# A change to a kernel

A Trainium2 kernel in raw Bass. Each change is traced through the code before it is run; then its result is given, and at the end why.

## The inputs

From the reference program:

~~~python
kernel_name = 'mk_perceiver_d1_seqx_r8_78c792'
~~~

The reference program's inputs, by name, type and shape:

~~~text
x: float32 [16, 64, 512]
ctx_4096: float32 [16, 128, 512]
L0_xattn_Wq: float32 [4096, 512]
L0_xattn_Wk: float32 [1024, 512]
L0_xattn_Wv: float32 [1024, 512]
L0_xattn_Wd: float32 [512, 4096]
L0_attn_Wq: float32 [512, 512]
L0_attn_bq: float32 [512]
L0_attn_Wk: float32 [512, 512]
L0_attn_bk: float32 [512]
L0_attn_Wv: float32 [512, 512]
L0_attn_bv: float32 [512]
L0_attn_Wo: float32 [512, 512]
L0_attn_bo: float32 [512]
L0_ffn_W_base: float32 [512, 512]
L0_ffn_b_base: float32 [512]
L0_ffn_W_gate: float32 [8, 512]
L0_ffn_W_thr: float32 [1, 512]
L0_ffn_b_thr: float32 [1]
L0_ffn_A: float32 [8, 16, 512]
L0_ffn_B: float32 [8, 512, 16]
~~~

## The kernel

This version passes the check below. Parts that the changes do not touch are left out, as marked.

~~~python
from contextlib import ExitStack
import concourse.bass as bass
from concourse import mybir
F32 = mybir.dt.float32
F32R = mybir.dt.float32r
ALU = mybir.AluOpType
ACT = mybir.ActivationFunctionType
AXX = mybir.AxisListType.X
P = 128
B, S, D = 16, 64, 512
KT = D // P
TOK = B * S
NT = TOK // P
HALF = TOK // 2
HB = B // 2
DH = 128
NKV = 8
REP = 4
# ... lines 19 to 24 left out
X_SCALE = float(DH) ** -0.5
# ... lines 26 to 28 left out
ST = 3
# ... lines 30 to 47 left out
def build(nc, x, ctxT, w_k, w_v, w_q, w_d, w_s, w_o, w_b, w_ag, w_eb, consts, bias_cols, bias_rows, b_thr,
          kscr, vscr, out):
    es = ExitStack()
    with es:
# ... lines 52 to 79 left out
        wdh = sb(xs, "wdh", [P, REP, D], F32R)
        wdl = sb(xs, "wdl", [P, REP, D], F32R)
        w7 = [sb(xs, f"w7{i}", [P, 2, 7 * 256], F32R) for i in range(2)]
        qr = sb(xs, "qr", [P, B, REP, S])
        kr = sb(xs, "kr", [P, B, S])
        cq = [sb(xs, f"cq{i}", [P, HALF]) for i in range(2)]
        u2 = sb(xs, "u2", [P, HALF])
        pc = sb(xs, "pc", [P, HALF])
        xt = sb(xs, "xt", [P, KT, TOK], F32R)
        ch = sb(xs, "ch", [P, 2, 8, P], F32R)
        cl = sb(xs, "cl", [P, 2, 8, P], F32R)
        vv = sb(xs, "vv", [P, HB, DH])
        pt = [sb(xs, f"pt{i}", [P, 512]) for i in range(2)]
# ... lines 93 to 128 left out
        kb[0] = sb(ss, "kb0", [P, HB, 2, S])
        qm[0] = sb(ss, "qm0", [P, HB, 2, S])
        vts = sb(ss, "vts", [P, HALF])
        vc[0] = sb(ss, "vc0", [P, HB, 2, 64])
        kb[1] = sb(ss, "kb1", [P, HB, 2, S])
        qm[1] = sb(ss, "qm1", [P, HB, 2, S])
# ... lines 135 to 142 left out
        osel = [sb(ss, f"osel{i}", [P, 2 * S]) for i in range(2)]
# ... lines 144 to 169 left out
        pj, sc, tp, pv = pb("pj"), pb("sc"), pb("tp"), pb("pv")
# ... lines 171 to 185 left out
        phi, plo_p, plo_d = sem("phi"), sem("plo_p"), sem("plo_d")
        kproj, vproj, vcp = sem("kproj"), sem("vproj"), sem("vcp")
        ln_cp, tdone, x7hi = sem("ln_cp"), sem("tdone"), sem("x7hi")
        x_done = sem("x_done")
        wsum, whi, wlo = sem("wsum"), sem("whi"), sem("wlo")
        stp, cadd, pcp = sem("stp"), sem("cadd"), sem("pcp")
        t1_done, swp, sin_done, rope = sem("t1_done"), sem("swp"), sem("sin_done"), sem("rope")
        wd_hi, wd_lo = sem("wd_hi"), sem("wd_lo")
        tp_t, tp_c = sem("tp_t"), sem("tp_c")
        scored, masked, maxed, subbed = sem("scored"), sem("masked"), sem("maxed"), sem("subbed")
        exped, summed, recd, normed = sem("exped"), sem("summed"), sem("recd"), sem("normed")
        pv_t, pv_hi, pv_lo = sem("pv_t"), sem("pv_hi"), sem("pv_lo")
        outx = sem("outx")
        lhi, llo = sem("lhi"), sem("llo")
        ln_hi, ln2_lo, ln3_lo = sem("ln_hi"), sem("ln2_lo"), sem("ln3_lo")
        proj, pj_act = sem("proj"), sem("pj_act")
        zeroed, bq_done = sem("zeroed"), sem("bq_done")
        vt_t, vc_done = sem("vt_t"), sem("vc_done")
        pt_t, pt_done = sem("pt_t"), sem("pt_done")
        spv, ssel, ssel1 = sem("spv"), sem("ssel"), sem("ssel1")
        o_hi, o_lo = sem("o_hi"), sem("o_lo")
        xbo, outp, sadd = sem("xbo"), sem("outp"), sem("sadd")
        hg_t, hg_c, gate, gexp, hw_done = sem("hg_t"), sem("hg_c"), sem("gate"), sem("gexp"), sem("hw_done")
        hw_t, hw_hi, hw_lo = sem("hw_t"), sem("hw_hi"), sem("hw_lo")
        fin_t, fin = sem("fin_t"), sem("fin")
        ident = cst[:, C_ID:C_ID + P]
        def rep(ap, n):
            return ap.unsqueeze(1).to_broadcast([ap.shape[0], n, S])
        def per_group(ap, n):
# ... lines 215 to 221 stand in the diff
        N_SS = SCH * NSU
        XD0 = 7
# ... lines 224 to 231 stand in the diff
        x7src = [xblock(0, 0), xblock(1, 0), xblock(1, 1), xblock(0, 0), xblock(1, 1), xblock(0, 1), xblock(1, 0)]
        def x7b(i, hl):
            if i >= 5:
                kh, h = (((1, 1), (0, 1)), ((0, 0), (1, 0)))[i - 5][hl]
                return xt[:, 2 * kh:2 * kh + 2, h * HALF:(h + 1) * HALF]
            return x7[:, i, hl, :].rearrange("p (k t) -> p k t", k=2)
        def q_out(p, k):
            r, h = RES[k]
            return qr[:, h * HB:(h + 1) * HB, 2 * p + r, :]
        def bs(ap):
            return ap.rearrange("p (b s) -> p b s", s=S)
        late = []
        for t in range(KT):
            late.append((w_s[t, :, 0:1024], ws[t][:, 0, :, 0:256], ws[t][:, 1, :, 0:256], 256))
            late.append((w_s[t, :, 1024:1536], ws[t][:, 0, :, 256:384], ws[t][:, 1, :, 256:384], 128))
        for i in range(2):
            late.append((w_o[:, i * 1024:(i + 1) * 1024], woh[:, 2 * i:2 * i + 2, :], wol[:, 2 * i:2 * i + 2, :], D))
        N_SELF = len(late)
        for i in range(2):
            late.append((w_b[:, i * 1024:(i + 1) * 1024], wbh[:, 2 * i:2 * i + 2, :], wbl[:, 2 * i:2 * i + 2, :], D))
        late.append((w_eb, weh[:, :].unsqueeze(1), wel[:, :].unsqueeze(1), D))
        LATE_AT = {4: 1, 5: 4, 6: 8, 7: 10, 8: 16, 9: 20}
        BIAS_AT = (6, 7, 11, 12, 14, 15, 18, 19)
        OUT_AT = N_SS - 6
        OUT_SHARE, OUT_STEP = 8, 4
        def late_raw(i):
            width = late[i][3]
            n = late[i][1].shape[1]
            return raw2[i % 2][:, 0:n * width].rearrange("p (k c) -> p k c", k=n)
        def ln_bank(n):
            if n < NT:
                return sc[:, n % 2, :]
            t, b = (((sc, 0), (sc, 1), (pv, 0), (pv, 1)), ((pv, 0), (pv, 1), (tp, 1), (tp, 0)),
                    ((sc, 0), (sc, 1), (tp, 0), (tp, 1)), ((tp, 0), (tp, 1), (tp, 0), (tp, 1)))[n // 4 - 2][n % 4]
# ... lines 266 to 270 left out
        def fin_bank(i):
            return (pj, pv, tp)[i // 2 % 3][:, i % 2, :]
# ... lines 273 to 275 left out
        t1f, swf = t1 + [pt[0], t1x], sw + swx
        block = es.enter_context(nc.Block())
        @block.sync
        def _(sp):
# ... lines 280 to 299 left out
            def load_vv(g, h):
                sp.dma_start(vv[:, 4 * h:4 * h + 4, :], vscr[g, :, 4 * h:4 * h + 4, :]).then_inc(s_vv[h], 16)
# ... lines 302 to 398 left out
        def _(pool):
# ... lines 400 to 409 left out
            def rope_sin(par, n):
                pool.wait_ge(swp, n + 1)
                pool.tensor_tensor(bs(sw[par][:, :]), bs(sw[par][:, :]), rep(cst[:, C_SIN:C_SIN + S], HB),
# ... lines 413 to 443 left out
            def first_sin(i):
                pool.wait_ge(swp, Q0 + i + 1)
                pool.tensor_tensor(bs(swf[i % 4][:, :]), bs(swf[i % 4][:, :]), rep(cst[:, C_SIN:C_SIN + S], HB),
# ... lines 447 to 462 left out
            def head(g, n, more, first=False):
# ... lines 464 to 469 left out
                for p in range(2):
                    for k in range(4):
                        rope_sin(k % 2, ri(2 * n + p, k))
                        if more or p == 0 or k < 2:
# ... lines 474 to 477 left out
                    if more:
# ... lines 479 to 553 left out
        def _(act):
            def hi(src, dst, s):
                act.activation(dst, src, ACT.Copy).then_inc(s, 1)
# ... lines 557 to 565 left out
            def swap(par, src):
                act.activation(sw[par][0:64, :], src[64:128, :], ACT.Copy)
                act.activation(sw[par][64:128, :], src[0:64, :], ACT.Copy).then_inc(swp, 1)
# ... lines 569 to 573 left out
            def ln_copy(n):
                act.wait_ge(ln_t, n + 1)
                act.activation(cT[:, :, n * P:(n + 1) * P], ln_bank(n).rearrange("p (k t) -> p k t", k=KT),
                               ACT.Copy).then_inc(ln_cp, 1)
            def v_copy(vi):
# ... lines 579 to 581 left out
                act.activation(vst[vi % 2][:, :], pv[:, vi % 2, :], ACT.Copy).then_inc(vcp, 1)
            def block_hi(i):
# ... lines 584 to 589 left out
                if i >= 5:
                    act.wait_ge(x_done, 5)
# ... lines 592 to 597 left out
            def part_copy(dst, n, bank):
                act.wait_ge(stp, n)
                act.activation(dst[:, :], bank, ACT.Copy).then_inc(pcp, 1)
# ... lines 601 to 636 left out
            def swap_q(par, n, k, src, ready):
# ... lines 638 to 642 left out
                swap(par, src)
            def first_swap(i, src, ready=None, was=0):
# ... lines 645 to 649 left out
                act.activation(swf[i % 4][0:64, :], src[64:128, :], ACT.Copy)
                act.activation(swf[i % 4][64:128, :], src[0:64, :], ACT.Copy).then_inc(swp, 1)
            part_copy(pc, 1, A_BANK)
            for i in range(2):
                act.wait_ge(s_ks[i], 16 * NKT // 2)
            block_hi(5)
            part_copy(pcb, 3, B_BANK)
            first_swap(0, C_BANK)
            block_hi(6)
            first_swap(1, T_BANK)
            part_copy(u2, 5, A_BANK)
            part_copy(u2b, 6, B_BANK)
            part_copy(pc, 7, C_BANK)
            part_copy(pcb, 8, T_BANK)
            first_swap(2, cq[0], 3)
            first_swap(3, cq[1], 4)
            first_swap(4, A_BANK, None, 1)
            first_swap(5, B_BANK, None, 2)
            w7_hi(2, 0, raw8, 13)
            v_copy(12)
            first_swap(6, C_BANK, None, 3)
            v_copy(13)
            first_swap(7, T_BANK, None, 4)
            v_copy(14)
            v_copy(15)
            w7_hi(3, 1, raw8, 14)
            def exp(n, c, scale):
                act.wait_ge(subbed, n + 1)
                act.activation(sm4[c][:, :], sm4[c][:, :], ACT.Exp, scale=scale).then_inc(exped, 1)
# ... lines 679 to 687 stand in the diff
            def head(g, n, more, first=False):
                q = 4 * g
                def turn(p, k):
                    swap_q(k % 2, ri(2 * n + p, k), k, (C_BANK, cq[p], A_BANK, C_BANK)[k], 6 * n + 3 * p + 2)
                if first:
                    part_copy(pc, 14 * n + 1, A_BANK)
                exp(q, 0, X_SCALE)
                if not first:
                    part_copy(pc, 14 * n + 1, A_BANK)
                exp(q + 1, 1, X_SCALE)
# ... lines 698 to 724 stand in the diff
                else:
                    act.wait_ge(stp, 14 * n + 7)
                    wdhi(g + 1, 0, wd7h)
                    wdhi(g + 1, 1, wd7h)
                turn(1, 0)
# ... lines 730 to 747 stand in the diff
                head(g, g + 1, True)
            head(NKV - 2, NKV - 1, False)
            def late_hi(i):
                act.wait_ge(s_l[i % 2], 16 * (i // 2 + 1))
                act.activation(late[i][1], late_raw(i), ACT.Copy).then_inc(lhi, 1)
            def ln_hi_tile(n, also=None):
                i = n % NT
                act.wait_ge(ln_t, n + 1)
                src = ln_bank(n).rearrange("p (k t) -> p k t", k=KT)
                if also is not None:
                    act.activation(also[:, :, i * P:(i + 1) * P], src, ACT.Copy)
                hi(src, xh[:, :, i * P:(i + 1) * P], ln_hi)
            def k_tile(v):
                t, h = UNITS[v]
                act.wait_ge(proj, ST * v + 1)
                src = bs(pj[:, (ST * v) % 2, :])
                for j in range(4):
                    r = slice(32 * j, 32 * j + 32)
                    last = act.activation(kb[v % 2][r, :, j % 2, :], src[r], ACT.Identity, bias=bcol[r, 1, t:t + 1])
                last.then_inc(pj_act, 1)
            def q_tile(v):
                t, h = UNITS[v]
                act.wait_ge(proj, ST * v + 2)
                src = bs(pj[:, (ST * v + 1) % 2, :])
                for par in range(2):
                    last = act.activation(qm[v % 2][:, :, par, :], src, ACT.Identity,
                                          bias=bqm[:, par, t:t + 1], scale=cst[:, C_PAR + par:C_PAR + par + 1])
                last.then_inc(pj_act, 1)
            def v_tile(v):
                act.wait_ge(proj, ST * v + 3)
                act.activation(vts[:, :], pj[:, (ST * v + 2) % 2, :], ACT.Copy).then_inc(pj_act, 1)
            def pt_copy(n):
                act.wait_ge(pt_t, n + 1)
                act.activation(pts[n % 2][:, :], tp[:, n % 2, :], ACT.Copy).then_inc(pt_done, 1)
            def vc_copy(v):
                act.wait_ge(vt_t, v + 1)
                src = tp[:, 0, :].rearrange("p (b t j d) -> p b t j d", b=4, t=2, j=2)
                dst = vc[v % 2][:, :, :, :].rearrange("p (b o) t c -> p b o t c", o=2)
                for j in range(2):
                    for odd in range(2):
                        last = act.activation(dst[64 * j:64 * j + 64, :, odd, :, 32 * j:32 * j + 32],
                                              src[64 * odd:64 * odd + 64, :, :, j, :], ACT.Copy)
# ... lines 790 to 795 left out
            exp(q, 0, X_SCALE)
            exp(q + 1, 1, X_SCALE)
            p_copy(q, 0)
            c_hi(q, 0)
            exp(q + 2, 2, X_SCALE)
            p_copy(q + 1, 1)
            exp(q + 3, 3, X_SCALE)
# ... lines 803 to 805 left out
            for par in range(2):
                act.activation(bqm[:, par, :], bcol[:, 0, :], ACT.Copy,
                               scale=cst[:, C_PAR + par:C_PAR + par + 1]).then_inc(bq_done, 1)
            c_hi(q + 1, 1)
            p_copy(q + 2, 2)
            late_hi(2)
            p_copy(q + 3, 3)
            late_hi(3)
            c_hi(q + 2, 2)
            c_hi(q + 3, 3)
# ... lines 816 to 824 left out
            exp(N_SM, 0, S_SCALE)
            exp(N_SM + 1, 1, S_SCALE)
# ... lines 827 to 830 left out
            for n in range(N_SS):
                v, c = n // SCH, n % SCH
                if n % 2 == 0:
                    pt_copy(n)
                    pt_copy(n + 1)
                    if n + 2 < N_SS:
                        exp(N_SM + n + 2, (n + 2) % 4, S_SCALE)
                        exp(N_SM + n + 3, (n + 3) % 4, S_SCALE)
# ... lines 839 to 861 left out
            for i in range(2):
                act.wait_ge(hw_t, i + 1)
                hi(sc[:, i, :], hth[:, i * 512:(i + 1) * 512], hw_hi)
        @block.vector
        def _(dve):
# ... lines 867 to 913 left out
            def ln_half(first):
                ln_apply(first)
                for n in range(first + 1, first + 4):
                    ln_apply(n)
                    ln_lo(n - 1)
                ln_lo(first + 3)
# ... lines 920 to 929 left out
            def t1_mul(par, n, src):
                dve.wait_ge(rope, n - 1)
                dve.tensor_tensor(bs(t1[par][:, :]), bs(src), rep(cst[:, C_COS:C_COS + S], HB),
                                  ALU.mult).then_inc(t1_done, 1)
            def t1_k(ki):
# ... lines 935 to 937 left out
                dve.tensor_tensor(bs(t1[ki % 2][:, :]), bs(k_bank[ki % 4]), rep(cst[:, C_COS:C_COS + S], HB),
                                  ALU.mult).then_inc(t1_done, 1)
            def block_lo(i):
                dve.wait_ge(x7hi, i + 1)
                dve.tensor_tensor(x7b(i, 1), x7src[i], x7b(i, 0).bitcast(F32), ALU.subtract).then_inc(x_done, 1)
# ... lines 943 to 962 left out
            def first_t1(i, src, was=0):
                dve.wait_ge(rope, Q0 + was)
                dve.tensor_tensor(bs(t1f[i % 4][:, :]), bs(src), rep(cst[:, C_COS:C_COS + S], HB),
# ... lines 966 to 971 left out
            def c_add(products, copies, bank, copy, o=None):
                dve.wait_ge(stp, products)
                dve.wait_ge(pcp, copies)
                dve.tensor_tensor(bank if o is None else o[:, :], bank, copy[:, :], ALU.add).then_inc(cadd, 1)
# ... lines 976 to 1015 left out
            A2, C2 = B_BANK, T_BANK
            for p, (c, copy) in enumerate(((C_BANK, pc), (C2, pcb))):
# ... lines 1018 to 1022 left out
            for p, (a, copy) in enumerate(((A_BANK, pc), (A2, pcb))):
# ... lines 1024 to 1026 left out
            for p, a in enumerate((A_BANK, A2)):
                dve.wait_ge(stp, 11 + p)
                first_t1(4 + p, a, 1 + p)
            c_add(13, 3, C_BANK, u2)
            w7_lo(2, 0, 0)
            dve.wait_ge(cadd, 5)
            first_t1(6, C_BANK, 3)
            w7_lo(2, 0, 1)
            first_add(4, 4)
            first_add(5, 5)
            c_add(14, 4, C2, u2b)
            dve.wait_ge(cadd, 6)
            first_t1(7, C2, 4)
            first_add(6, 6)
            first_add(7, 7)
            w7_sum(3)
            def mask_max(n, c):
                s3 = bs(sm4[c][:, :])
                dve.wait_ge(scored, n + 1)
                dve.tensor_tensor(s3, bs(sc[:, c % 2, :]), mask3, ALU.add).then_inc(masked, 1)
                dve.wait_ge(masked, n + 1)
                dve.tensor_reduce(mx[:, c, :], s3, AXX, ALU.max).then_inc(maxed, 1)
            def mask_max_s(n):
                c = n % 4
                dve.wait_ge(scored, N_SM + n // 2 * 2 + 2)
                dve.tensor_tensor(sm4[c][:, :].rearrange("p (a n s) -> p a n s", a=2, s=S),
                                  sc[:, :, n % 2 * 256:n % 2 * 256 + 256].rearrange("p a (n s) -> p a n s", s=S), mask4,
                                  ALU.add).then_inc(masked, 1)
                dve.wait_ge(masked, N_SM + n + 1)
                dve.tensor_reduce(mx[:, c, :], bs(sm4[c][:, :]), AXX, ALU.max).then_inc(maxed, 1)
            def sum_rec(n, c):
                dve.wait_ge(exped, n + 1)
# ... lines 1059 to 1067 stand in the diff
                c = slice(2 * i, 2 * i + 2)
                dve.tensor_tensor(lo[:, c].rearrange("p k c -> p (k c)"), rawd[i][:, :],
                                  h[:, c].rearrange("p k c -> p (k c)").bitcast(F32), ALU.subtract).then_inc(wd_lo, 1)
            def out_add(g, j, banks=O_BANK):
                dve.wait_ge(outx, 8 * g + j + 1)
                dve.tensor_tensor(X[:, j, :], X[:, j, :], banks[j], ALU.add).then_inc(x_done, 1)
            def head(g, n, more, first=False):
                q = 4 * g
                def c_mix(p, k):
                    m = 2 * n + p
                    if k == 0:
                        c_add(7 * m + 2, 3 * m + 1, C_BANK, pc)
                    elif k == 1:
                        dve.wait_ge(swp, ri(m, 0) + 1)
                        c_add(7 * m + 5, 3 * m + 3, A_BANK, pc, cq[p])
                    else:
                        c_add(7 * m + 7, 3 * m + 2, C_BANK, u2)
                def t1_q(p, k):
                    m = 2 * n + p
                    if k == 2:
                        dve.wait_ge(stp, 7 * m + 6)
                        t1_mul(0, ri(m, 2), A_BANK)
                    else:
                        dve.wait_ge(cadd, 3 * m + (0, 1, 0, 2)[k] + 1)
                        t1_mul(k % 2, ri(m, k), cq[p][:, :] if k == 1 else C_BANK)
                mask_max(q, 0)
                mask_max(q + 1, 1)
                sum_rec(q, 0)
                c_mix(0, 0)
                if first:
                    t1_q(0, 0)
                    sum_rec(q + 1, 1)
                    w7_lo(3, 1, 0)
                    w7_lo(3, 1, 1)
                    for i in range(2):
                        dve.wait_ge(s_vs[i], 16 * NVT // 2)
                else:
                    sum_rec(q + 1, 1)
                    t1_q(0, 0)
                mask_max(q + 2, 2)
                mask_max(q + 3, 3)
                if not first:
                    wd_split(g, 0, wdh, wdl)
                c_mix(0, 1)
                t1_q(0, 1)
                if first:
                    wd_split(g, 0, wdh, wdl)
                c_lo(q, 0)
                wd_split(g, 1, wdh, wdl)
# ... lines 1117 to 1124 stand in the diff
                if more:
                    w7_sum(2 * n + 2)
                else:
                    wd_split(g + 1, 0, wd7h, wd7l)
                c_mix(1, 0)
                t1_q(1, 0)
                out_add(g, 2)
                out_add(g, 3)
                c_mix(1, 1)
                t1_q(1, 1)
                c_lo(q + 2, 2)
# ... lines 1136 to 1146 stand in the diff
                    out_add(g, 5)
                    out_add(g, 6)
                    out_add(g, 7)
            head(0, 1, True, True)
            with dve.Fori(1, NKV - 2) as g:
                head(g, g + 1, True)
            head(NKV - 2, NKV - 1, False)
            def out_stats(i):
                dve.wait_ge(x_done, XD0 + 8 * (NKV - 1) + i + 1)
                ln_stats(i)
            q, g = 4 * (NKV - 1), NKV - 1
            dve.wait_ge(stp, 7 * N_PAIR)
            wd_split(g, 1, wd7h, wd7l)
            mask_max(q, 0)
            mask_max(q + 1, 1)
            sum_rec(q, 0)
            sum_rec(q + 1, 1)
# ... lines 1164 to 1170 stand in the diff
            out_add(g - 1, 7)
            c_lo(q + 1, 1)
            out_add(g, 0, O7_BANK)
            out_stats(0)
            out_add(g, 1, O7_BANK)
            out_stats(1)
            c_lo(q + 2, 2)
            out_add(g, 2, O7_BANK)
            out_stats(2)
            out_add(g, 3, O7_BANK)
            out_stats(3)
            ln_eps(0)
            c_lo(q + 3, 3)
            ln_apply(NT)
            ln_apply(NT + 1)
            out_add(g, 4, O7_BANK)
            ln_apply(NT + 2)
            ln_apply(NT + 3)
            out_add(g, 5, O7_BANK)
            for n in range(NT, NT + 4):
                ln_lo(n)
            out_stats(4)
            out_add(g, 6, O7_BANK)
            out_stats(5)
            out_add(g, 7, O7_BANK)
            out_stats(6)
            out_stats(7)
            ln_eps(1)
            for n in range(NT + 4, 2 * NT):
# ... lines 1200 to 1208 left out
            def vc_copy(v):
                h = v % 2
                dve.wait_ge(vt_t, v + 1)
                src = tp[:, 0, :].rearrange("p (b t j d) -> p b t j d", b=4, t=2, j=2)
                dst = vc[h][:, :, :, :].rearrange("p (b o) t c -> p b o t c", o=2)
                for j in range(2):
                    for odd in range(2):
                        last = dve.tensor_copy(dst[64 * j:64 * j + 64, :, odd, :, 32 * j:32 * j + 32],
                                               src[64 * odd:64 * odd + 64, :, :, j, :])
                last.then_inc(vc_done, 1)
            def select_out(n):
                v, c = n // SCH, n % SCH
                t, h = UNITS[v]
                src = pv[:, n % 2, 0:256].rearrange("p (b r q) -> p b r q", b=2, r=2)
# ... lines 1223 to 1225 left out
                o3 = osel[n % 2][:, :].rearrange("p (b q) -> p b q", q=S)
                dve.tensor_scalar(o3, src[:, :, 0, :], cst[:, C_PAR:C_PAR + 1], bcol[:, 2, t:t + 1],
# ... lines 1228 to 1231 left out
                dve.scalar_tensor_tensor(ot[v % 2][:, c * P:(c + 1) * P].rearrange("p (b q) -> p b q", q=S),
                                         src[:, :, 1, :], cst[:, C_PAR + 1:C_PAR + 2], o3,
# ... lines 1234 to 1283 left out
            def hg_copy(i):
                dve.wait_ge(hg_t, i + 1)
                dve.tensor_copy(hg[:, 2 * i:2 * i + 2, :],
                                sc[:, i % 2, 0:2 * (P + NG)].rearrange("p (a c) -> p a c", a=2)).then_inc(hg_c, 1)
# ... lines 1288 to 1325 left out
            for i in range(2):
                dve.wait_ge(hw_hi, i + 1)
                dve.tensor_tensor(htl[:, i * 512:(i + 1) * 512], sc[:, i, :],
# ... lines 1329 to 1334 left out
        def _(pe):
# ... lines 1336 to 1369 left out
            def v_tile(vi):
# ... lines 1371 to 1375 left out
                for k in range(KT):
                    for part, (a, r) in enumerate(((cxh, 0), (cxh, 1), (cxl, 0))):
                        last = pe.matmul(pv[:, vi % 2, :], a[:, k, tok], wv[gg][:, r, k, :],
# ... lines 1379 to 1384 left out
            def product(bank, p, w, xb, start, stop):
                for k in range(2):
                    wh, wl = (w7[p][:, i, w * 256 + k * P:w * 256 + (k + 1) * P] for i in range(2))
                    mh, ml = (x7b(xb, i)[:, k, :] for i in range(2))
                    for part, (a, r) in enumerate(((wh, mh), (wh, ml), (wl, mh))):
                        last = pe.matmul(bank, a, r, start=(start and k == 0 and part == 0),
# ... lines 1391 to 1393 left out
            for _ in range(WARM_UP):
                pe.matmul(pv[:, 0, :], x7[:, 0, 0, 0:P], x7[:, 0, 0, P:640], start=True, stop=True)
# ... lines 1396 to 1399 left out
                    v_tile(i)
                    if LN_AT <= i < LN_AT + 4:
                        ln1(2 * (i - LN_AT))
                        ln1(2 * (i - LN_AT) + 1)
            A2, C2 = B_BANK, T_BANK
            pe.wait_ge(t1_done, NKT)
            pe.wait_ge(swp, NKT)
            for p, (a, c) in enumerate(((A_BANK, C_BANK), (A2, C2))):
                pe.wait_ge(wlo, 2 + 2 * p)
                pe.wait_ge(x_done, 2)
                product(a, p, W_11, X_11, True, False).then_inc(stp, 1)
                product(c, p, W_12, X_21, True, True).then_inc(stp, 1)
            for p, a in enumerate((A_BANK, A2)):
                pe.wait_ge(x_done, 5)
                pe.wait_ge(pcp, 1 + p)
                product(a, p, W_S2, X_T2, False, False).then_inc(stp, 1)
            for p, c in enumerate((C_BANK, C2)):
                pe.wait_ge(swp, Q0 + 1 + p)
                product(c, p, W_S1, X_T1, True, False).then_inc(stp, 1)
            for p, a in enumerate((A_BANK, A2)):
                pe.wait_ge(x_done, 6)
                pe.wait_ge(pcp, 3 + p)
                product(a, p, W_S3, X_T3, False, False).then_inc(stp, 1)
            for p, a in enumerate((A_BANK, A2)):
                pe.wait_ge(x_done, 7)
                pe.wait_ge(cadd, 3 + p)
                product(a, p, W_22, X_T4, False, True).then_inc(stp, 1)
            for p, c in enumerate((C_BANK, C2)):
                pe.wait_ge(pcp, 5 + p)
# ... lines 1429 to 1440 stand in the diff
                        blk = (b // 2 * 2 + hp) * 2 + b % 2
                        for r in range(2):
                            last = pe.matmul(sc[64 * r:64 * r + 64, c, blk * S:(blk + 1) * S],
                                             qr[:, bb, 2 * hp + r, :], kr[:, bb, :], start=True, stop=True)
                last.then_inc(scored, 1)
            def p_transposes(g, j):
                pe.wait_ge(normed, 4 * g + j + 1)
# ... lines 1448 to 1464 stand in the diff
                h, i = j // 4, j % 4
                if i % 2 == 0:
                    pe.wait_ge(pv_lo, 4 * g + 2 * h + i // 2 + 1)
                c, at = i // 2, i % 2 * REP
                for r in range(first, end):
                    if j == 0 and r % 2 == 0:
                        pe.wait_ge(wd_lo, 2 * g + r // 2 + 1)
                    for part, (a, w) in enumerate(((ch, wh), (cl, wh), (ch, wl))):
                        last = pe.matmul(banks[j], a[:, c, at + r, :], w[:, r, :],
                                         start=(r == 0 and part == 0), stop=(r == REP - 1 and part == 2))
                if end == REP:
                    last.then_inc(outx, 1)
            def head(g, n, more, first=False):
                def free(m):
                    pe.wait_ge(t1_done, ri(m - 1, 2) + 1)
                    pe.wait_ge(swp, ri(m - 1, 2) + 1)
                def added(j):
                    pe.wait_ge(x_done, XD0 + 8 * g + j + 1)
# ... lines 1483 to 1488 stand in the diff
                if not first:
                    free(m)
                product(A_BANK, 0, W_11, X_11, True, False).then_inc(stp, 1)
                pe.wait_ge(swp, ri(m, 0))
                added(-1)
                product(C_BANK, 0, W_12, X_21, True, True).then_inc(stp, 1)
                if first:
                    pe.wait_ge(rope, ri(m, 0))
                scores_x(g, 2)
                scores_x(g, 3)
                pe.wait_ge(wlo, 2 * m + 2)
                pe.wait_ge(pcp, 3 * m + 1)
                product(A_BANK, 0, W_S2, X_T2, False, False).then_inc(stp, 1)
# ... lines 1502 to 1526 stand in the diff
                added(0)
                out_x(g, 3)
# ... lines 1529 to 1548 stand in the diff
            head(0, 1, True, True)
            with pe.Fori(1, NKV - 2) as g:
                head(g, g + 1, True)
            head(NKV - 2, NKV - 1, False)
            def proj_s(v, tile, first=0, end=3 * KT):
                t, h = UNITS[v]
                k = ST * v + tile
                c = (slice(0, P), slice(256, 384), slice(P, 256))[tile]
                tok = slice(h * HALF, (h + 1) * HALF)
                if first == 0:
                    proj_s_free(k, t, h, tile)
                for m in range(first, end):
                    i, part = m // 3, m % 3
                    if k == 0:
                        i, part = (m // 2, m % 2 * 2) if m < 2 * KT else (m - 2 * KT, 1)
                        if m == 2 * KT:
                            pe.wait_ge(ln2_lo, 4)
                    last = pe.matmul(pj[:, k % 2, :], ws[t][:, part // 2, i, c], (xl if part == 1 else xh)[:, i, tok],
                                     start=(m == 0), stop=(m == 3 * KT - 1))
                if end == 3 * KT:
                    last.then_inc(proj, 1)
            def proj_s_free(k, t, h, tile):
                if k == 0:
                    pe.wait_ge(ln_hi, 4)
                    pe.wait_ge(x_done, XD0 + 8 * NKV - 3)
                elif k == 1:
                    pe.wait_ge(x_done, XD0 + 8 * NKV - 1)
                elif k == 2 * ST:
                    pe.wait_ge(ln2_lo, NT)
                if k >= 2:
# ... lines 1579 to 1581 left out
            def proj_s_share(v, c):
                tiles = ([(v + 1, 2)] if 0 < v < NSU - 1 else []) + ([(v + 2, 0), (v + 2, 1)] if v + 2 < NSU else [])
                cuts = {3: (0, 9, 18, 27, 36), 2: (0, 0, 8, 16, 24), 1: (0, 6, 12, 12, 12), 0: (0,) * 5}[len(tiles)]
                for i, (n, tile) in enumerate(tiles):
                    first, end = (min(max(cuts[c + j] - 3 * KT * i, 0), 3 * KT) for j in range(2))
                    if first < end:
                        proj_s(n, tile, first, end)
# ... lines 1589 to 1597 left out
            def scores_s(n):
# ... lines 1599 to 1602 left out
                pe.wait_ge(masked, N_SM + n // 2 * 2)
                at = n % 2 * 2
                for b in range(2):
                    bb = 2 * c + b
                    for par in range(2):
                        for r in range(2):
                            rows = slice(64 * r, 64 * r + 64)
                            last = pe.matmul(sc[64 * par:64 * par + 64, r, (at + b) * P:(at + b + 1) * P],
                                             qm[h][rows, bb, par, :], kb[h][rows, bb, :, :], start=True, stop=True)
# ... lines 1612 to 1621 left out
                    last = pe.transpose(tp[:, n % 2, i * P:(i + 1) * P], sm4[n % 4][:, i * P:(i + 1) * P], ident)
                last.then_inc(pt_t, 1)
            def pv_s(n):
                v, c = n // SCH, n % SCH
                h = v % 2
                pe.wait_ge(pt_done, n + 1)
                if n >= 2:
                    pe.wait_ge(ssel, n - 1)
                for b in range(2):
                    for t in range(2):
                        last = pe.matmul(pv[64 * t:64 * t + 64, n % 2, b * P:(b + 1) * P],
                                         vc[h][:, 2 * c + b, t, :],
                                         pts[n % 2][:, (2 * t + b) * P:(2 * t + b + 1) * P], start=True, stop=True)
                last.then_inc(spv, 1)
            def ln2(i):
                if i < 2:
                    pe.wait_ge(masked, N_SM - 1 + i)
                elif i < 4:
                    pe.wait_ge(pv_lo, N_SM)
                elif i < 6:
                    pe.wait_ge(ln2_lo, i - 1)
                else:
                    pe.wait_ge(x_done, XD0 + 8 * NKV)
                ln_tile(NT + i)
            def added(g, j):
                pe.wait_ge(x_done, XD0 + 8 * g + j + 1)
            g = NKV - 1
            last7 = (O7_BANK, wd7h, wd7l)
            pe.wait_ge(t1_done, ri(N_PAIR - 1, 2) + 1)
            pe.wait_ge(swp, ri(N_PAIR - 1, 2) + 1)
# ... lines 1652 to 1660 stand in the diff
            p_transposes(g, 0)
            pe.wait_ge(swp, Q0 + 8 * NKV)
            out_x(g - 1, 7, O6_BANK, end=REP // 2)
# ... lines 1664 to 1680 stand in the diff
            added(g, 2)
            out_x(g, 5, *last7)
            ln2(0)
            ln2(1)
            added(g, 3)
            out_x(g, 6, *last7)
            ln2(2)
            ln2(3)
            added(g, 5)
            out_x(g, 7, *last7)
            proj_s(0, 0)
            proj_s(0, 1)
            proj_s(0, 2)
            scores_s(0)
            scores_s(1)
            for i in range(4, 8):
                ln2(i)
            proj_s(1, 0)
            scores_s(2)
            scores_s(3)
            proj_s(1, 1)
            v_transposes_s(0)
            proj_s(1, 2)
            def ln3(i):
                if i == 0:
                    pe.wait_ge(masked, N_SM + N_SS)
                elif i >= 4:
                    pe.wait_ge(ln3_lo, i - 1)
                ln_tile(2 * NT + i)
            def out_s(i, first=0, end=3 * KT):
                if first == 0:
                    out_s_free(i)
                tok = slice(i * P, (i + 1) * P)
                for m in range(first, end):
# ... lines 1715 to 1761 left out
            def hidden(i):
# ... lines 1763 to 1769 left out
                o = sc[:, i // 2 % 2, (i % 2) * (P + NG):(i % 2 + 1) * (P + NG)]
# ... lines 1771 to 1774 left out
            def base(i, first=0, end=KT):
# ... lines 1776 to 1786 left out
                for k in range(first, end):
# ... lines 1788 to 1820 left out
            for i in range(NT):
                pe.wait_ge(hw_done, i + 1)
                last = pe.transpose(sc[:, i // 4, (i % 4) * P:(i % 4 + 1) * P], hw[:, i, :], ident)
                if i % 4 == 3:
                    last.then_inc(hw_t, 1)
            base(5, first=3)
# ... lines 1827 to 1831 left out
def kernel(x, ctx_4096, L0_xattn_Wq, L0_xattn_Wk, L0_xattn_Wv, L0_xattn_Wd, L0_attn_Wq, L0_attn_bq,
# ... lines 1833 to 1842 left out
    ang = (np.arange(S, dtype=np.float32)[None, :] * inv.astype(np.float32)[:, None]).astype(np.float32)
    consts[:, C_COS:C_COS + S] = np.concatenate([np.cos(ang), np.cos(ang)], 0)
    consts[:, C_SIN:C_SIN + S] = np.concatenate([-np.sin(ang), np.sin(ang)], 0)
    row = np.arange(P)[:, None] % S
    consts[:, C_MASK:C_MASK + S] = np.where(np.arange(S)[None, :] <= row, 0.0, NEG)
    consts[:, C_PAR] = np.arange(P) // SD % 2 == 0
    consts[:, C_PAR + 1] = np.arange(P) // SD % 2 == 1
    def rows(w):
        return A(w).T.reshape(-1, P, A(w).shape[0]).transpose(1, 0, 2)
    xin = A(x).reshape(NT, P, D).transpose(1, 0, 2)
    ctxT = A(ctx_4096)[:, :S, :].reshape(TOK, KT, P).transpose(2, 1, 0)
    wq, wk, wv = (rows(w) for w in (L0_xattn_Wq, L0_xattn_Wk, L0_xattn_Wv))
    wd = rows(L0_xattn_Wd)
# ... lines 1856 to 1866 left out
    sq, sk, sv = (rows(w) for w in (L0_attn_Wq, L0_attn_Wk, L0_attn_Wv))
# ... lines 1868 to 1872 left out
    arrays = {
        "x": xin, "ctxT": ctxT, "w_k": w_k, "w_v": w_v, "w_q": w_q, "w_d": w_d, "w_s": w_s,
        "w_o": rows(L0_attn_Wo).reshape(P, -1), "w_b": rows(L0_ffn_W_base).reshape(P, -1),
        "w_ag": np.concatenate([rows(A(L0_ffn_A).reshape(NE * NR, D)), rows(L0_ffn_W_gate), rows(L0_ffn_W_thr)], 2),
# ... lines 1877 to 1891 left out
    return r.results[0]["out"].reshape(P, NT, D).transpose(1, 0, 2).reshape(B, S, D)
~~~

## The check

Each version is built for the chip and then run in the instruction-level simulator with its race detector on. The run must end, and the outputs must be finite and agree with the reference within bounds. A version can fail by a data race, a semaphore race, a deadlock, NaN or inf, wrong values, a read of memory that it has not written, or a refusal by the build. The simulator fills memory that was never written with NaN and refuses most reads of bytes that still belong to an earlier tile.

## Change 1, to the kernel above

~~~diff
--- before.py
+++ after.py
@@ -215,7 +215,7 @@
             return ap.unsqueeze(2).to_broadcast([P, n, S])
         mask3 = rep(cst[:, C_MASK:C_MASK + S], 8)
         mask4 = cst[:, C_MASK:C_MASK + S].unsqueeze(1).unsqueeze(1).to_broadcast([P, 2, 4, S])
-        pv4 = pv[:, :, :].rearrange("p a (n q) -> p a n q", q=S)
+        pv4, sc4 = (t[:, :, :].rearrange("p a (n q) -> p a n q", q=S) for t in (pv, sc))
         def by_bank(t, c):
             return t[:, c, :, :].rearrange("p n (a q) -> p a n q", q=S)
         N_SM = 4 * NKV
@@ -224,8 +224,8 @@
         N_PAIR = 2 * NKV
         k_bank = [pj[:, 0, :], pj[:, 1, :], tp[:, 0, :], tp[:, 1, :]]
         A_BANK, B_BANK, C_BANK, T_BANK = pj[:, 0, :], pj[:, 1, :], tp[:, 1, :], tp[:, 0, :]
-        O_BANK = [B_BANK, sc[:, 0, :], sc[:, 1, :], B_BANK, sc[:, 0, :], sc[:, 1, :], B_BANK, C_BANK]
-        O6_BANK = [B_BANK, sc[:, 0, :], sc[:, 1, :], B_BANK, sc[:, 0, :], A_BANK, B_BANK, C_BANK]
+        O_BANK = [B_BANK, pv[:, 0, :], pv[:, 1, :], B_BANK, B_BANK, pv[:, 0, :], pv[:, 1, :], C_BANK]
+        O6_BANK = [B_BANK, pv[:, 0, :], pv[:, 1, :], B_BANK, B_BANK, A_BANK, B_BANK, C_BANK]
         O7_BANK = [B_BANK, A_BANK, C_BANK, B_BANK, A_BANK, C_BANK, B_BANK, C_BANK]
         def xblock(kh, h):
             return cT[:, 2 * kh:2 * kh + 2, h * HALF:(h + 1) * HALF]
@@ -679,9 +679,9 @@
             def p_copy(q, c):
                 act.wait_ge(tp_t, q + 1)
                 act.activation(pt[c % 2][:, :], T_BANK, ACT.Copy).then_inc(tp_c, 1)
-            def c_hi(q, c):
+            def c_hi(q, c, src=pv4):
                 act.wait_ge(pv_t, q + 1)
-                act.activation(by_bank(ch, c % 2), pv4, ACT.Copy).then_inc(pv_hi, 1)
+                act.activation(by_bank(ch, c % 2), src, ACT.Copy).then_inc(pv_hi, 1)
             def wdhi(g, i, dst):
                 act.wait_ge(s_rd[i], 16 * (g + 1))
                 hi(rawd[i][:, :], dst[:, 2 * i:2 * i + 2].rearrange("p k c -> p (k c)"), wd_hi)
@@ -698,27 +698,25 @@
                 if first:
                     turn(0, 0)
                     wdhi(g, 0, wdh)
-                    part_copy(u2, 14 * n + 3, A_BANK)
-                    p_copy(q, 0)
-                    part_copy(pc, 14 * n + 4, C_BANK)
-                    exp(q + 2, 2, X_SCALE)
-                    wdhi(g, 1, wdh)
                 else:
                     act.wait_ge(stp, 14 * n + 2)
                     wdhi(g, 0, wdh)
                     turn(0, 0)
-                    wdhi(g, 1, wdh)
+                    p_copy(q, 0)
                     part_copy(u2, 14 * n + 3, A_BANK)
-                    exp(q + 2, 2, X_SCALE)
+                if first:
+                    part_copy(u2, 14 * n + 3, A_BANK)
                     p_copy(q, 0)
-                    part_copy(pc, 14 * n + 4, C_BANK)
+                part_copy(pc, 14 * n + 4, C_BANK)
+                p_copy(q + 1, 1)
+                exp(q + 2, 2, X_SCALE)
                 exp(q + 3, 3, X_SCALE)
                 c_hi(q, 0)
+                wdhi(g, 1, wdh)
                 turn(0, 1)
-                p_copy(q + 1, 1)
+                c_hi(q + 1, 1, sc4)
                 turn(0, 2)
                 turn(0, 3)
-                c_hi(q + 1, 1)
                 part_copy(pc, 14 * n + 8, A_BANK)
                 if more:
                     w7_hi(2 * n + 2, 0, raw8, 14 * n + 7)
@@ -730,18 +728,16 @@
                 part_copy(u2, 14 * n + 10, A_BANK)
                 p_copy(q + 2, 2)
                 part_copy(pc, 14 * n + 11, C_BANK)
+                p_copy(q + 3, 3)
                 if not more:
                     turn(1, 1)
                 c_hi(q + 2, 2)
                 if more:
                     turn(1, 1)
-                p_copy(q + 3, 3)
+                c_hi(q + 3, 3, sc4)
                 turn(1, 2)
-                if not more:
-                    turn(1, 3)
-                c_hi(q + 3, 3)
+                turn(1, 3)
                 if more:
-                    turn(1, 3)
                     w7_hi(2 * n + 3, 1, raw8, 14 * n + 14)
             head(0, 1, True, True)
             with act.Fori(1, NKV - 2) as g:
@@ -1059,9 +1055,9 @@
                 dve.tensor_reduce(zs[:, c, :], bs(sm4[c][:, :]), AXX, ALU.add).then_inc(summed, 1)
                 dve.wait_ge(summed, n + 1)
                 dve.reciprocal(rz[:, c, :], zs[:, c, :]).then_inc(recd, 1)
-            def c_lo(q, c):
+            def c_lo(q, c, src=pv4):
                 dve.wait_ge(pv_hi, q + 1)
-                dve.tensor_tensor(by_bank(cl, c % 2), pv4, by_bank(ch, c % 2).bitcast(F32),
+                dve.tensor_tensor(by_bank(cl, c % 2), src, by_bank(ch, c % 2).bitcast(F32),
                                   ALU.subtract).then_inc(pv_lo, 1)
             def wd_split(g, i, h, lo):
                 dve.wait_ge(wd_hi, 2 * g + i + 1)
@@ -1117,8 +1113,8 @@
                 t1_q(0, 2)
                 c_mix(0, 3)
                 t1_q(0, 3)
+                c_lo(q + 1, 1, sc4)
                 out_add(g, 0)
-                c_lo(q + 1, 1)
                 sum_rec(q + 2, 2)
                 sum_rec(q + 3, 3)
                 out_add(g, 1)
@@ -1136,11 +1132,11 @@
                 t1_q(1, 2)
                 c_mix(1, 3)
                 t1_q(1, 3)
+                c_lo(q + 3, 3, sc4)
                 if not more:
                     rope_add_q(0, ri(2 * n + 1, 2), q_out(1, 2))
                     out_add(g, 4)
                     rope_add_q(1, ri(2 * n + 1, 3), q_out(1, 3))
-                c_lo(q + 3, 3)
                 if more:
                     w7_sum(2 * n + 3)
                     out_add(g, 4)
@@ -1164,7 +1160,7 @@
             out_add(g - 1, 5, O6_BANK)
             mask_max(q + 2, 2)
             mask_max(q + 3, 3)
-            out_add(g - 1, 6)
+            out_add(g - 1, 6, O6_BANK)
             c_lo(q, 0)
             sum_rec(q + 2, 2)
             sum_rec(q + 3, 3)
@@ -1429,12 +1425,10 @@
                 product(c, p, W_S4, X_22, False, True).then_inc(stp, 1)
             for i in range(12, NVT):
                 v_tile(i)
-            def scores_x(g, j, held=False):
+            def scores_x(g, j):
                 h, c = j // 2, j % 2
                 if h == 1:
                     pe.wait_ge(masked, 4 * g + j - 1)
-                else:
-                    pe.wait_ge(x_done, XD0 + 8 * g - 3 + (0 if held else c))
                 for b in range(4):
                     bb = 8 * h + 4 * c + b
                     for hp in range(2):
@@ -1448,17 +1442,15 @@
                 for b in range(4):
                     last = pe.transpose(T_BANK[:, b * P:(b + 1) * P], sm4[j][:, b * P:(b + 1) * P], ident)
                 last.then_inc(tp_t, 1)
-            def pv_x(g, j):
+            def pv_x(g, j, bank=pv):
                 h, c = j // 2, j % 2
                 pe.wait_ge(tp_c, 4 * g + j + 1)
                 if c == 0:
                     pe.wait_ge(s_vv[h], 16 * (g + 1))
-                if j:
-                    pe.wait_ge(pv_lo, 4 * g + j)
                 for bp in range(2):
                     for bo in range(2):
                         rows, cols = slice(64 * bo, 64 * bo + 64), slice(bp * 256, (bp + 1) * 256)
-                        last = pe.matmul(pv[:, bo, cols], vv[rows, 4 * h + 2 * c + bp, :], pt[c][rows, cols],
+                        last = pe.matmul(bank[:, bo, cols], vv[rows, 4 * h + 2 * c + bp, :], pt[c][rows, cols],
                                          start=True, stop=True)
                 last.then_inc(pv_t, 1)
             def out_x(g, j, banks=O_BANK, wh=wdh, wl=wdl, first=0, end=REP):
@@ -1483,6 +1475,8 @@
                 m = 2 * n
                 pe.wait_ge(rope, Q0 + 6 if first else ri(m, 0))
                 pe.wait_ge(s_kr, 16 * (g + 1))
+                if not first:
+                    pe.wait_ge(pv_lo, 4 * g)
                 scores_x(g, 0)
                 scores_x(g, 1)
                 pe.wait_ge(wlo, 2 * m + 1)
@@ -1502,25 +1496,26 @@
                 p_transposes(g, 0)
                 pe.wait_ge(swp, ri(m, 0) + 1)
                 product(C_BANK, 0, W_S1, X_T1, True, False).then_inc(stp, 1)
+                pe.wait_ge(tp_c, 4 * g + 1)
+                p_transposes(g, 1)
                 pe.wait_ge(pcp, 3 * m + 2)
                 product(A_BANK, 0, W_S3, X_T3, False, False).then_inc(stp, 1)
-                pv_x(g, 0)
+                added(-2)
+                pv_x(g, 0, pv)
+                pe.wait_ge(masked, 4 * g + 4)
+                pv_x(g, 1, sc)
                 pe.wait_ge(cadd, 3 * m + 2)
                 product(A_BANK, 0, W_22, X_T4, False, True).then_inc(stp, 1)
-                p_transposes(g, 1)
                 product(C_BANK, 0, W_S4, X_22, False, True).then_inc(stp, 1)
-                added(-2)
+                added(-4)
                 out_x(g, 0)
-                pv_x(g, 1)
                 m = 2 * n + 1
                 pe.wait_ge(wlo, 2 * m + 2)
                 free(m)
                 product(A_BANK, 1, W_11, X_11, True, False).then_inc(stp, 1)
-                pe.wait_ge(masked, 4 * g + 3)
                 out_x(g, 1)
                 pe.wait_ge(swp, ri(m, 0))
                 product(C_BANK, 1, W_12, X_21, True, True).then_inc(stp, 1)
-                pe.wait_ge(masked, 4 * g + 4)
                 out_x(g, 2)
                 pe.wait_ge(pcp, 3 * m + 1)
                 product(A_BANK, 1, W_S2, X_T2, False, False).then_inc(stp, 1)
@@ -1529,20 +1524,22 @@
                 p_transposes(g, 2)
                 pe.wait_ge(swp, ri(m, 0) + 1)
                 product(C_BANK, 1, W_S1, X_T1, True, False).then_inc(stp, 1)
+                pe.wait_ge(tp_c, 4 * g + 3)
+                p_transposes(g, 3)
                 pe.wait_ge(pcp, 3 * m + 2)
                 product(A_BANK, 1, W_S3, X_T3, False, False).then_inc(stp, 1)
-                pv_x(g, 2)
+                added(2)
+                pv_x(g, 2, pv)
+                pe.wait_ge(pv_lo, 4 * g + 2)
+                pv_x(g, 3, sc)
                 pe.wait_ge(cadd, 3 * m + 2)
                 product(A_BANK, 1, W_22, X_T4, False, True).then_inc(stp, 1)
-                p_transposes(g, 3)
                 product(C_BANK, 1, W_S4, X_22, False, True).then_inc(stp, 1)
-                pv_x(g, 3)
-                added(1)
+                added(3)
                 out_x(g, 4)
                 if more:
-                    added(2)
                     out_x(g, 5)
-                    added(3)
+                    added(4)
                     out_x(g, 6)
                     pe.wait_ge(swp, ri(m, 3) + 1)
                     out_x(g, 7)
@@ -1652,9 +1649,10 @@
             out_x(g - 1, 5, O6_BANK)
             pe.wait_ge(rope, Q0 + 8 * NKV)
             pe.wait_ge(s_kr, 16 * NKV)
-            scores_x(g, 0, True)
-            scores_x(g, 1, True)
-            added(g - 1, 3)
+            pe.wait_ge(pv_lo, 4 * g)
+            scores_x(g, 0)
+            scores_x(g, 1)
+            added(g - 1, 4)
             out_x(g - 1, 6, O6_BANK)
             scores_x(g, 2)
             scores_x(g, 3)
@@ -1664,17 +1662,20 @@
             pv_x(g, 0)
             p_transposes(g, 1)
             out_x(g - 1, 7, O6_BANK, first=REP // 2)
+            pe.wait_ge(pv_lo, 4 * g + 1)
             pv_x(g, 1)
             added(g - 1, 6)
             out_x(g, 0, *last7)
             p_transposes(g, 2)
             out_x(g, 1, *last7)
+            pe.wait_ge(pv_lo, 4 * g + 2)
             pv_x(g, 2)
             p_transposes(g, 3)
             added(g - 1, 7)
             out_x(g, 2, *last7)
             added(g, 0)
             out_x(g, 3, *last7)
+            pe.wait_ge(pv_lo, 4 * g + 3)
             pv_x(g, 3)
             added(g, 1)
             out_x(g, 4, *last7)
~~~

### Trace

1. Inventory, in diff order.
- `sc4` is a view of `sc` shaped like `pv4`.
- `O_BANK` and `O6_BANK` move the outputs from `sc` to `pv`: 1→pv0, 2→pv1, 4→B, 5→pv0 (A in `O6_BANK`), 6→pv1 (B in `O6_BANK`).
- ACT: `c_hi` takes a source. `p_copy(q+1)`, `p_copy(q+3)` and the odd `c_hi` move earlier; `wdhi(g,1)` moves later.
- DVE: `c_lo` takes a source, the odd ones read `sc4`, and they come before `out_add(g,0)` and the last rope adds. The tail's output 6 uses `O6_BANK`.
- PE: `scores_x` loses its `x_done` wait and `pv_x` its `pv_lo` wait. Odd `pv_x` in heads writes `sc`. Transposes 1 and 3 move before W_S3. Explicit `tp_c`, `masked`, `pv_lo` and `added` waits appear; the tail gets `pv_lo` waits.

2. Is `sc` free when scores start? In loop heads its last user is `pv_x(g-1,3,sc)`, read by `c_hi(q+3,3,sc4)` and then `c_lo(q+3,3,sc4)`. PE waits `pv_lo >= 4*g`; for g=1 that is 4, the fourth `c_lo`, which itself waited `pv_hi`. No output uses `sc` in these heads, so the removed `x_done` wait has nothing left to protect. For g=0, `rope >= Q0+6` stands behind swaps that ACT issued after its earlier copies. Scores 2 and 3 keep `masked` 4g+1 and 4g+2.

3. Does `pv_x(g,1,sc)` overwrite unread scores? `pe.wait_ge(masked, 4 * g + 4)` comes first, and `masked` is incremented by the add that reads `sc`. The later reduce reads only `sm4`. `pv_x(g,3,sc)` waits `pv_lo >= 4g+2`, i.e. the `c_lo` of the previous `sc` contents. Both are ordered.

4. `pv` now alternates between PV products and outputs.
- `pv_x(g,0)`: `added(-2)` is `x_done >= XD0+8g-1`, which is output 6 of g-1; at g=1 it is 14 = 7+7. Outputs 5 and 6 are thus read. At g=0 it asks for 6, and the 7 block subtractions supply it.
- `out_x(g,1)` into pv0: `out_x(g,0)` already waited `pv_lo >= 4g+1`.
- `out_x(g,2)` into pv1 has `pv_lo >= 4g+2`.
- `pv_x(g,2)`: `added(2)` covers outputs 1 and 2.
- Outputs 5 and 6: `out_x(g,4)` waited `pv_lo >= 4g+3`.

Every reuse of a `pv` bank follows a completed reader.

5. B now holds outputs 0, 3, 4. Output 0 waits `added(-4)` (output 4 of g-1), output 3 waits `added(0)`, output 4 waits `added(3)`. At g=0, B's last query readers are items 5 of the first ropes, within `rope >= Q0+6`. Output 7 in C waits `swp`; is the DVE read of C by `t1_q(1,3)` also finished? `out_x(g,6)` waits `pv_lo >= 4g+4`, and `c_lo(q+3,3,sc4)` follows `t1_q(1,3)` on DVE's strict FIFO queue, so it is.

6. T_BANK and `pt`. Transposes 1 wait `tp_c >= 4g+1`, transposes 3 wait 4g+3. Transposes 2 follow `pv_x(g,1)`, which waited 4g+2, and the next head's follow `pv_x(g,3)`, which waited 4g+4. `p_copy(q+2)` rewrites pt[0] after `c_hi(q)` waited `pv_t >= q+1`; `p_copy(q+3)` rewrites pt[1] after `c_hi(q+1)` waited q+2. The next head follows `c_hi(q+2)` and `c_hi(q+3)` the same way.

7. `ch`/`cl` slots. Slot 0 is rewritten after `pv_x(g,0)`, behind outputs 4 and 5 of g-1 on PE; slot 1 after `pv_x(g,1)`, behind outputs 6 and 7. In the second half, outputs 0 to 3 are all issued before `pv_x(g,2)`. The Trainium skill's TensorE page states that matmuls start and complete in program order, so `pv_t` covers those reads. `wdhi(g,1)` now sits after `c_hi(q,0)`, later than before, and `out_x(g,0)` still waits `wd_lo >= 2g+2` at r=2.

8. Deadlock, first half of a middle head. ACT: `turn(0,0)`, `p_copy(q)`, u2 at stp 14n+3, pc at 14n+4, `p_copy(q+1)`, two exps, `c_hi(q)`, `wdhi`, `turn(0,1)`, `c_hi(q+1)`. PE: W_S2, transposes 0, W_S1, transposes 1, W_S3 (`pcp >= 3m+2`, the u2 copy), pv 0, pv 1, W_22 (`cadd >= 3m+2`). DVE reaches both masks before `c_mix(0,1)`, so `masked` 4g+4 does not depend on W_S3. `c_lo(q)` needs the exps, whose masks come earlier. `wd_split(g,1)` needs `wdhi(g,1)`, which depends on neither turn 1 nor W_22. No cycle in the printed part.

9. Second half. `added(2)` before `pv_x(g,2)`: DVE runs `out_add(g,2)` before `c_mix(1,1)`, so only W_12 and the pc copy precede it. With `more` false, `turn(1,1)` sits before `c_hi(q+2)`; it needs `c_mix(1,1)`, which needs W_S3, issued before `pv_x(g,2)`. `c_lo(q+3)` precedes the rope adds, and its `c_hi` sits before `turn(1,2)`, so it awaits none of them. `added(4)` needs `out_x(g,4)`, already issued.

10. Could Pool's order close a cycle? Transposes 1 now precede W_S3, so `normed` q+2 must not wait for `turn(0,1)`; likewise `normed` q+4 must not wait for `turn(1,1)`. Pool lines 464-469 and 474-477 are left out. DVE produces the sums for q+1 before `c_mix(0,1)` and those for q+3 before `c_mix(1,0)`, so the visible inputs are early enough. The Pool placement stays unseen.

11. Tail. `pv_lo >= 4g` (28) frees both `sc` and `pv`. Output 6 of head 6 goes to B after `added(g-1,4)`, and the DVE add names `O6_BANK` too, so reader and writer agree. Output 5 uses A on both sides. Tail `pv_x(g,1..3)` have explicit `pv_lo` 4g+1..3, which replace the removed `if j` wait; tail `c_hi`/`c_lo` default to `pv4`, matching the default bank `pv`. `O7_BANK` output 0 in B waits `added(g-1,6)`, which is the B output.

12. Legality: ACT and DVE read fp32 PSUM. `c_lo` has one PSUM input, with `ch` in SBUF. Each `pv_x` matmul writes 256 columns of one bank with a start and a stop, and no other group is open in that bank then, so no accumulation group is cut.

13. Weighing: the riskiest new access is `pv_x(g,1,sc)` over the scores, closed by `pe.wait_ge(masked, 4 * g + 4)`. The next is the scores over `sc`, closed by `pe.wait_ge(pv_lo, 4 * g)`. The residual risk is a deadlock through Pool's unseen order. The forecast is a pass.

Verdict before the run: it passes the check (chance of passing: 84 in 100).

### Result

The version passed the check. It also gave the right result on a Trainium2 chip.

## Why change 1 passed

A near version failed with a data race:

~~~text
PsumBankConflict: PSUM bank conflict (core 0): DVE READ(pv) and the earlier PE WRITE(pv) both use PSUM bank 7, partitions 0-31, and nothing orders them: the earlier instruction is PE instruction #2514 and engine DVE is only synchronized with PE instructions through #2500.
Prior Instruction I-5003 :  PE Matmult out=[dt.float32@pv_set+768:[[1024, 128], [1, 256]]] in=[dt.float32@pt0_set+33024:[[512, 64], [1, 256]], dt.float32@vv_set+65664:[[1024, 64], [1, 128]]] start_tensor_calc=True stop_tensor_calc=True tile_size=(64, 128) tile_position=(64, 0)  update:S[pv_t]++1
[cut]
~~~

From that version to this one:

~~~diff
--- before.py
+++ after.py
@@ -1161,5 +1161,5 @@
             mask_max(q + 2, 2)
             mask_max(q + 3, 3)
-            out_add(g - 1, 6)
+            out_add(g - 1, 6, O6_BANK)
             c_lo(q, 0)
             sum_rec(q + 2, 2)
~~~

The easiest place to break was the tail's output 6 of head `g - 1`. Before the change `O_BANK[6]` and `O6_BANK[6]` were both `B_BANK`; the change makes them differ, and with `g = NKV - 1` PE issues `out_x(g - 1, 6, O6_BANK)`. That writes `B_BANK`, after `added(g - 1, 4)` has shown B's previous output was read. The DVE line `out_add(g - 1, 6, O6_BANK)` reads the same bank, and its `outx` wait orders the pair.

The near version kept `out_add(g - 1, 6)`, whose default `O_BANK[6]` is now `pv[:, 1, :]`. Its `outx` wait covers the B write but not the later `pv_x`, which is filling both `pv` banks. The message fits: a DVE read of `pv` in bank 7 against PE #2514, a matmul from `pt0_set` to `pv_set+768` that updates `pv_t`. DVE was synchronized with PE only through #2500. The pair is likely this `out_add` and the tail's `pv_x(g, 0)`. The deciding rule, from the message, is that two engines' accesses to one PSUM bank and partitions must be ordered. The Trainium skill's PSUM page gives the same rule for the chip.

Elsewhere, `added(-2)` and `added(2)` free `pv` from outputs, `masked >= 4 * g + 4` frees `sc` from scores, and `pv_lo >= 4 * g` frees it for the next head.

The trace in hindsight. The forecast was right. Step 11 decided it: "the DVE add names `O6_BANK` too, so reader and writer agree", exactly the line the near version lacked. Step 13 ranked the `sc` overwrites as riskier, but their waits were correctly closed in steps 2 and 3.

Step 9 is false in "only W_12 and the pc copy precede it". On DVE, `c_lo(q + 1, 1, sc4)`, `out_add(g, 0)`, both `sum_rec` calls, `out_add(g, 1)`, `c_mix(1, 0)` and `t1_q(1, 0)` also precede `out_add(g, 2)`. None of these printed lines needs `pv_x(g, 2)`, so no cycle follows.

Step 10 left the Pool order open, and step 2's case of g = 0 leaned on left-out startup lines. The pass in the simulator settles both for the checker; the chip run gave the right result.

To carry over. When a change moves accumulator outputs to other PSUM banks through default bank lists, pair every producing call with its consuming call, the peeled tail included, and check that both name the same bank.
